# A change to a kernel

A Trainium2 kernel in raw Bass. Each change is traced through the code before it is run; then its result is given, and at the end why.

## The inputs

From the reference program:

~~~python
kernel_name = 'mk_hybrid_d1_jaxref_r8_7b8462'
~~~

The reference program's inputs, by name, type and shape:

~~~text
L0_attn_a_x: float32 [2, 1024, 128]
L0_attn_a_Wq: float32 [128, 1024]
L0_attn_a_Wkv: float32 [128, 128]
L0_attn_a_Wout: float32 [1024, 128]
L0_attn_a_bout: float32 [128]
L0_attn_a_rel_emb: float32 [32, 16]
L0_attn_b_qkv_w: float32 [128, 384]
L0_attn_b_qkv_b: float32 [384]
L0_attn_b_w1_write: float32 [128, 64]
L0_attn_b_w2_write: float32 [128, 64]
L0_attn_b_w1_read: float32 [128, 64]
L0_attn_b_w2_read: float32 [128, 64]
L0_attn_b_kv_geo_w: float32 [128, 256]
L0_attn_b_out_w: float32 [128, 128]
L0_attn_b_out_b: float32 [128]
L0_attn_b_kv_gate: float32 []
L0_attn_b_mem_scale: float32 [16]
L0_attn_b_decay_logits: float32 [16]
L0_ffn_router_w: float32 [128, 8]
L0_ffn_w1: float32 [8, 128, 512]
L0_ffn_b1: float32 [8, 512]
L0_ffn_w2: float32 [8, 512, 128]
L0_ffn_b2: float32 [8, 128]
~~~

## The kernel

This version passes the check below. Parts that the changes do not touch are left out, as marked.

~~~python
import numpy as np
import concourse.bass as bass
from concourse import mybir
from contextlib import ExitStack
F32 = mybir.dt.float32
F32R = mybir.dt.float32r
BF16 = mybir.dt.bfloat16
I32 = mybir.dt.int32
ALU = mybir.AluOpType
ACT = mybir.ActivationFunctionType
AX = mybir.AxisListType
P = 128
BATCH, SEQ, D = 2, 1024, 128
TOK = BATCH * SEQ
TILES = TOK // P
QT = SEQ // P
BANK = 512
BLK = BANK // P
EPS = 1e-5
MASKED = 1e30
A_HEADS, A_DH = 16, 64
# ... lines 22 to 24 left out
B_HEADS, B_DH = 16, 8
GRP = 4
REP = P // (GRP * B_DH)
PAIRS = 21
ROWS = 7 * B_HEADS
E, F, CAP = 8, 512, TOK // 8
FB = F // P
SLOTS = E * CAP
DW = D + 4
class Chain:
    def __init__(self, eng, sem):
        self.eng, self.sem, self.n = eng, sem, 0
    def __call__(self, ins):
        self.n += 1
        ins.then_inc(self.sem, 1)
        self.eng.wait_ge(self.sem, self.n)
class Phase:
    def __init__(self, nc, name):
        self.nc, self.name = nc, name
# ... lines 44 to 46 left out
    def sem(self, name):
        sem = self.ctx.enter_context(self.nc.semaphore(f"{self.name}_{name}"))
        self.used.append(sem)
        return sem
    def psum(self, name, shape):
        return self.ctx.enter_context(self.nc.psum_tensor(f"{self.name}_{name}", shape, F32))
    def sb(self, name, shape, dt=F32):
        return self.ctx.enter_context(self.nc.sbuf_tensor(f"{self.name}_{name}", shape, dt))
    def block(self):
        return self.ctx.enter_context(self.nc.Block())
    def __exit__(self, *a):
# ... lines 58 to 62 left out
            else:
                runs.append(range(n, n + 1))
        for run in runs:
# ... lines 66 to 72 stand in the diff
        self.mean, self.rstd, self.gate = (rows[:, :, D + i] for i in range(1, 4))
# ... lines 74 to 86 stand in the diff
    for i in range(c * BLK):
        nc.tensor.matmul(out, route.ones_bf[:, :], route.mask_bf[:, i:i + 1, :].to_broadcast([P, BLK, E]), start=False, stop=False)
    for s in range(1, BLK):
        ins = nc.tensor.matmul(out[:, s:BLK, :], route.ones_bf[:, :], route.mask_bf[:, c * BLK:(c + 1) * BLK - s, :], start=False, stop=s == BLK - 1)
    return ins
def dispatch(nc, name, X, stats, xn, xnT, ident, router, route, first, xe_dram, sent, loads, out_b=None):
    NC = TILES // BLK
    CHUNKS = range(first, NC)
    with Phase(nc, name) as ph:
        var, rank, best, mask, mask_bf, ex = route.var, route.rank, route.best, route.mask, route.mask_bf, route.ex
        kept, row, m1, m2, m3, m4, found, slot = route.kept, route.row, route.m1, route.m2, route.m3, route.m4, route.found, route.slot
        dev = ph.sb("dev", [P, TILES])
        bank = [ph.psum(f"bank{i}", [P, BANK]) for i in range(NC)]
        logit = [ph.psum(f"logit{i}", [P, BANK // E, E]) for i in range(2)]
        count = [ph.psum(f"count{i}", [P, BANK // E, E]) for i in range(2)]
# ... lines 102 to 108 stand in the diff
        block = ph.block()
        loads(block)
        parts = (range(0, 2 * BLK), range(2 * BLK, TILES)) if first == 0 else tuple(range(c * BLK, (c + 1) * BLK) for c in CHUNKS)
        def nth(c):
            return c - first + 1
        @block.tensor
        def _(pe):
            def turn(c):
                for j in range(BLK):
                    i = c * BLK + j
                    pe.wait_ge(xn_ready, i - first * BLK + 1)
                    ins = nc.tensor.transpose(bank[c][:, j * P:(j + 1) * P], xn[:, i, 0:D], ident[:, :])
                ins.then_inc(turned, 1)
            def logits(c):
                pe.wait_ge(copied, nth(c))
                for i in range(c * BLK, (c + 1) * BLK):
                    at = 1 + (i % QT) * P
                    ins = nc.tensor.matmul(logit[c % 2][:, i, :], xnT[:, i // QT, at:at + P], router[:, :], start=True, stop=True)
                ins.then_inc(routed, 1)
            def counts(c):
                pe.wait_ge(masked, nth(c))
                if c >= first + 2:
                    pe.wait_ge(placed, nth(c) - 2)
                count_places(nc, route, c, count[c % 2][:, 0:BLK, :]).then_inc(counted, 1)
            if first == 0:
                turn(0)
                logits(0)
                counts(0)
                turn(1)
                for c in range(1, NC):
                    logits(c)
# ... lines 140 to 145 stand in the diff
                    for j in range(BLK):
                        ins = nc.tensor.transpose(bank[k][:, j * P:(j + 1) * P], O_all[:, c * BLK + j, :], ident[:, :])
                    ins.then_inc(y_turned, 1)
# ... lines 149 to 158 left out
        def _(act):
            def deviation(k):
                act.wait_ge(var_ready, k + 1)
                rows = slice(parts[k].start, parts[k].stop)
                nc.scalar.activation(dev[:, rows], var[:, rows], ACT.Sqrt).then_inc(dev_ready, 1)
            def copy(c):
                act.wait_ge(turned, nth(c))
                b, at = c // (QT // BLK), 1 + (c % (QT // BLK)) * BANK
                nc.scalar.activation(xnT[:, b, at:at + BANK], bank[c][:, :], ACT.Copy).then_inc(copied, 1)
# ... lines 168 to 174 stand in the diff
                    act.wait_ge(y_turned, k + 1)
                    nc.scalar.activation(oT[k][:, :], bank[k][:, :], ACT.Copy).then_inc(y_moved, 1)
            deviation(0)
            if first:
# ... lines 179 to 187 left out
        def _(dve):
            link = Chain(dve, chain)
            def variance(k):
                for i in parts[k]:
                    ins = nc.vector.bn_aggr(route.moments[:, i, :], stats[:, i, :])
                link(ins)
                rows = slice(parts[k].start, parts[k].stop)
                nc.vector.tensor_scalar(var[:, rows], route.rstd[:, rows], EPS, None, ALU.add).then_inc(var_ready, 1)
            def inverse(k):
                rows = slice(parts[k].start, parts[k].stop)
                dve.wait_ge(dev_ready, k + 1)
                link(nc.vector.reciprocal(route.rstd[:, rows], dev[:, rows]))
            def normal(c):
                for i in range(c * BLK, (c + 1) * BLK):
                    nc.vector.tensor_scalar(xn[:, i, 0:D], X[:, i, :], route.mean[:, i:i + 1], route.rstd[:, i:i + 1],
                                            ALU.subtract, ALU.mult).then_inc(xn_ready, 1)
# ... lines 204 to 215 stand in the diff
                link(nc.vector.tensor_reduce(chunk(m4, c), chunk(ex, c), AX.X, ALU.add))
                link(nc.vector.reciprocal(chunk(m4, c), chunk(m4, c)))
                nc.vector.tensor_tensor(chunk(route.gate, c), chunk(m3, c), chunk(m4, c), ALU.mult)
            def place(c):
# ... lines 220 to 225 left out
                nc.vector.scalar_tensor_tensor(chunk(slot, c), chunk(found, c), -1.0, chunk(route.spare, c), ALU.add, ALU.add).then_inc(placed, 1)
            def add_out(k):
                tiles = slice((first + k) * BLK, (first + k + 1) * BLK)
                dve.wait_ge(y_done, k + 1)
                nc.vector.tensor_tensor(X[:, tiles, :], X[:, tiles, :], bank[k][:, :].rearrange("p (j d) -> p j d", j=BLK), ALU.add).then_inc(summed, 1)
                dve.wait_ge(summed, k + 1)
# ... lines 232 to 238 stand in the diff
            if first == 0:
                inverse(0)
                normal(0)
                variance(1)
# ... lines 243 to 247 left out
                normal(2)
                normal(3)
                for c in range(1, NC):
                    choose(c)
# ... lines 252 to 261 stand in the diff
                    choose(c)
                    weigh(c)
# ... lines 264 to 270 stand in the diff
                send_tiles(nc, range(c * BLK, (c + 1) * BLK), route, xe_dram, sent)
def send_tiles(nc, tiles, route, xe_dram, sent):
# ... lines 273 to 279 stand in the diff
    UNITS = GROUPS * HS
    RING, SLOTS_S, RUN = 4, 3, 3
    QAT, RAT, YAT = 2, 5, 3
# ... lines 283 to 309 left out
    def in_turn(g, j):
        if 0 < g <= GROUPS:
            for i in steps_at(g - 1, j):
                yield "a", (g - 1, i)
                yield "b", (g - 1, i)
            if j == RAT:
                yield "r", g - 1
        if 2 <= g and j == YAT:
# ... lines 318 to 326 stand in the diff
        score = [ph.psum(f"score{i}", [P, 2 * BANK]) for i in range(2)]
        bank = [ph.psum(f"slot{i}", [P, BANK]) for i in range(SLOTS_S)]
        o_ps = ph.psum("o", [P, BANK])
        QS = [QS_0, [ph.sb(f"QS1{c}", [P, BLK, P], F32R) for c in "ab"]]
# ... lines 331 to 333 left out
        R = [ph.sb(f"R{i}", [P, BANK]) for i in range(2)]
        OT = [ph.sb(f"OT{i}", [P, BANK]) for i in range(2)]
        wide = [ph.sb(f"wide{i}", [P, BANK]) for i in range(2)]
        m_far, m_all = ph.sb("m_far", [P, HS]), ph.sb("m_all", [P, HS])
        rowsum, rinv = [ph.sb(f"rowsum{i}", [P, HS]) for i in range(2)], [ph.sb(f"rinv{i}", [P, HS]) for i in range(2)]
        first_done, qk_done, far_done, max_done, exp_done = (ph.sem(n) for n in ("first_done", "qk_done", "far_done", "max_done", "exp_done"))
        slot_filled, moved_a, moved_b = ph.sem("slot_filled"), ph.sem("moved_a"), ph.sem("moved_b")
# ... lines 341 to 346 stand in the diff
        def emptied(u):
            kind, key = kinds[u]
            if kind == "a":
                return moved_a, step_no[key] + 1
            if kind == "b":
                return moved_b, step_no[key] + 1
            if kind == "q":
# ... lines 354 to 360 stand in the diff
                if u >= SLOTS_S:
                    pe.wait_ge(*emptied(u - SLOTS_S))
                return bank[u % SLOTS_S]
            def queries(g):
                b, s = place(g)
                dst = open_slot(slot["q", g])
# ... lines 367 to 371 left out
                ins.then_inc(slot_filled, 1)
# ... lines 373 to 389 left out
            def turn(g, i, half):
                dst = open_slot(slot["ab"[half], (g, i)])
                if i == 0:
                    pe.wait_ge(exp_done, (g + 1) * HS)
                for jj in range(BLK):
                    ins = nc.tensor.transpose(dst[:, jj * P:(jj + 1) * P], probs(g)[:, 2 * jj + half, i * P:(i + 1) * P], ident[:, :])
                ins.then_inc(slot_filled, 1)
# ... lines 397 to 407 left out
            def spread_inverse(g):
                dst = open_slot(slot["r", g])
# ... lines 410 to 413 left out
                ins.then_inc(slot_filled, 1)
            def project(g):
                b, s = place(g)
                dst = open_slot(slot["y", g])
                pe.wait_ge(scaled, g + 1)
                if g == 0:
                    pe.wait_ge(biased, 1)
                for jj in range(BLK):
# ... lines 422 to 427 stand in the diff
                if j == 0 and g >= 2:
                    for i in range((steps(g - 2) - 1) // RUN * RUN, steps(g - 2)):
                        values(g - 2, i)
                if 0 < g <= GROUPS:
# ... lines 432 to 438 left out
                        spread_inverse(g - 1)
                if g >= 2 and j == YAT:
# ... lines 441 to 448 stand in the diff
                b, s = place(g)
                t, nk = g * HS + j, P * steps(g)
# ... lines 451 to 453 left out
                if j == 0 and g in (0, QT):
                    dve.wait_ge(bias_loaded[g // QT], 16)
# ... lines 456 to 477 left out
            def scale_sums(g):
# ... lines 479 to 482 left out
                nc.vector.tensor_tensor(OT[g % 2][:, :], o_ps[:, :], R[g % 2][:, :], ALU.mult).then_inc(scaled, 1)
            def add(g):
                b, s = place(g)
                u = slot["y", g]
                dve.wait_ge(slot_filled, u + 1)
                if s == 0 and tile(g) == 0:
                    dve.wait_ge(biased, b + 1)
                if s:
                    dve.wait_ge(added, g // QT * QT - QT + tile(g) + 1)
                x = X[:, b * QT + tile(g), :]
                nc.vector.tensor_tensor(x, x, bank[u % SLOTS_S][:, 0:P], ALU.add).then_inc(added, 1)
# ... lines 494 to 499 stand in the diff
                if j == 0 and g >= 2:
                    scale_sums(g - 2)
                if 0 < g <= GROUPS:
                    for i in steps_at(g - 1, j):
                        move(g - 1, i)
                    if j == 1:
# ... lines 506 to 511 stand in the diff
                u = slot["q", g]
                act.wait_ge(slot_filled, u + 1)
                if g >= 3:
                    act.wait_ge(queries_ready, 2 * (g - 2))
                nc.scalar.activation(raw[g % 2][:, :], bank[u % SLOTS_S][:, :], ACT.Copy, scale=scale).then_inc(copied, 1)
            def high_queries(g, half):
# ... lines 518 to 521 left out
                nc.scalar.activation(QS[g % 2][half].rearrange("p j q -> p (j q)")[own, :], raw[g % 2][own, :], ACT.Copy).then_inc(high_done, 1)
# ... lines 523 to 543 left out
            for g, j in TICKS:
# ... lines 545 to 551 left out
                        spread_rows(g - 1)
                if g + 1 < GROUPS and j == QAT:
                    copy_queries(g + 1)
# ... lines 555 to 560 stand in the diff
        @block.gpsimd
        def _(pool):
            def split_queries(g):
                for half in range(2):
# ... lines 565 to 568 left out
                    nc.gpsimd.tensor_tensor(q[other, :], raw[g % 2][own, :], q[own, :].bitcast(F32), ALU.subtract).then_inc(queries_ready, 1)
                pool.wait_ge(queries_ready, 2 * g)
            def widen(g):
                pool.wait_ge(inverted, g + 1)
                if g >= 2:
                    pool.wait_ge(slot_filled, slot["r", g - 2] + 1)
# ... lines 575 to 578 left out
            copies(pool, "bias", 0)
            for g in range(GROUPS):
                widen(g)
# ... lines 582 to 587 stand in the diff
                    copies(pool, "bias", 1)
                if g == 3:
                    copies(pool, "lines")
def attention_b(nc, name, QS4, KS4, V9, O_all, ident, hmask, ones_r, later, cols, bias_out, X, stats, w_out, xn, xnT, router, route, keep):
    NG = B_HEADS // GRP
    HALF = BANK // P
    S_STEPS = tuple((qt, c) for qt in range(QT) for c in range(1 + qt // HALF))
    T_STEPS = tuple((c, kt) for c in range(SEQ // BANK) for kt in range((c + 1) * HALF))
    PER = len(S_STEPS)
    GROUPS = BATCH * NG
# ... lines 598 to 600 left out
    RING, SLOTS_S = 4, 3
# ... lines 602 to 632 left out
    slot, opened, by_other = {}, 0, {}
# ... lines 634 to 638 left out
        for kind, k in (("max", turns_max(n)), ("out", turns_out(n))) + BESIDE.get(n, ()):
# ... lines 640 to 644 left out
    with Phase(nc, name) as ph:
        st = ph.psum("st", [P, GRP, BANK])
        bank = [ph.psum(f"slot{i}", [P, BANK]) for i in range(SLOTS_S)]
# ... lines 648 to 652 left out
        both = ph.sb("both", [P, GRP, HALF])
# ... lines 654 to 656 left out
        slot_filled, slot_free = ph.sem("slot_filled"), ph.sem("slot_free")
        joined, high, max_ready = ph.sem("joined"), ph.sem("high"), ph.sem("max_ready")
        shift_ready = ph.sem("shift_ready")
        st_done, exp_done, masked = ph.sem("st_done"), ph.sem("exp_done"), ph.sem("masked")
        pv_done, out_ready, inverted = ph.sem("pv_done"), ph.sem("out_ready"), ph.sem("inverted")
        oT = [xnT[:, 1, 1 + i * BANK:1 + (i + 1) * BANK] for i in range(2)]
        half, slope = ph.sb("half", [P, QT]), ph.sb("slope", [P, QT])
        x_biased, oT_ready, summed, var_ready, guessed = (ph.sem(n) for n in ("x_biased", "oT_ready", "summed", "var_ready", "guessed"))
        xn_ready, xnT_ready, ranked, exped, marked, placed, chain = (ph.sem(n) for n in ("xn_ready", "xnT_ready", "ranked", "exped", "marked", "placed", "chain"))
# ... lines 666 to 679 left out
        def place(m):
            G = m // PER
# ... lines 682 to 684 left out
            def open_slot(u):
                if u >= SLOTS_S:
                    pe.wait_ge(*emptied(u - SLOTS_S))
                return bank[u % SLOTS_S]
# ... lines 689 to 698 left out
            def turn_normal(c):
                pe.wait_ge(xn_ready, c + 1)
                turn(slot["xt", c], xn[:, c * BLK:(c + 1) * BLK, 0:D])
            def logits(c):
                dst = open_slot(slot["logit", c])
                pe.wait_ge(xnT_ready, c + 1)
                for j in range(BLK):
                    at = 1 + c * BANK + j * P
                    ins = nc.tensor.matmul(dst[:, j * E:(j + 1) * E], xnT[:, 0, at:at + P], router[:, :], start=True, stop=True)
                ins.then_inc(slot_filled, 1)
            def counts(c):
                dst = open_slot(slot["count", c])
                pe.wait_ge(marked, c + 1)
                count_places(nc, route, c, dst[:, 0:BLK * E].rearrange("p (t e) -> p t e", e=E)).then_inc(slot_filled, 1)
# ... lines 713 to 760 left out
            def turn(u, blocks):
                dst = open_slot(u)
                for j in range(HALF):
                    ins = nc.tensor.transpose(dst[:, j * P:(j + 1) * P], blocks[:, j, :], ident[:, :])
                ins.then_inc(slot_filled, 1)
# ... lines 766 to 793 left out
        def _(dve):
# ... lines 795 to 808 left out
            def finish_max(m):
                half = half_of(m)
                G = m // PER
                h = halves_before[m]
                dve.wait_ge(*emptied(slot["s", m, GRP - 1]))
                found = least[G % 2][:, 0, :, half * HALF:(half + 1) * HALF]
                if half:
                    nc.vector.tensor_tensor(both[:, :, :], found, least[G % 2][:, 1, :, HALF:], ALU.min).then_inc(joined, 1)
                    dve.wait_ge(joined, G + 1)
                    found = both[:, :, :]
                found = found.rearrange("p a q -> p q a")
                dst = cols[G % 2][:, half * HALF:(half + 1) * HALF, :].rearrange("p q (a r) -> p q a r", a=GRP)
# ... lines 821 to 832 left out
            def normalize(k):
# ... lines 834 to 837 left out
                got = bank[u % SLOTS_S][:, :].rearrange("p (j a r) -> p j a r", j=HALF, a=GRP)
# ... lines 839 to 842 left out
                dst = O_all[:, at:at + HALF, g * GRP * B_DH:(g + 1) * GRP * B_DH].rearrange("p j (a d) -> p j a d", a=GRP)
# ... lines 844 to 846 left out
            def add_out(c):
# ... lines 848 to 856 left out
            def variance():
                for i in range(QT):
                    ins = nc.vector.bn_aggr(route.moments[:, i, :], stats[:, i, :])
                link(ins)
                nc.vector.memset(half[:, :], -0.5)
                nc.vector.tensor_scalar(route.token[:, :], route.spare[:, :], -(SLOTS + 1.0), None, ALU.add)
                nc.vector.tensor_scalar(route.var[:, 0:QT], route.rstd[:, 0:QT], EPS, None, ALU.add).then_inc(var_ready, 1)
            def inverse():
                r = route.rstd[:, 0:QT]
                dve.wait_ge(guessed, 1)
                for _ in range(2):
                    link(nc.vector.tensor_tensor(slope[:, :], r, route.var[:, 0:QT], ALU.mult))
                    link(nc.vector.scalar_tensor_tensor(slope[:, :], slope[:, :], -0.5, r, ALU.mult, ALU.mult))
                    link(nc.vector.scalar_tensor_tensor(r, slope[:, :], 1.5, r, ALU.add, ALU.mult))
            def normal(c):
                for i in range(c * BLK, (c + 1) * BLK):
                    ins = nc.vector.tensor_scalar(xn[:, i, 0:D], X[:, i, :], route.mean[:, i:i + 1], route.rstd[:, i:i + 1], ALU.subtract, ALU.mult)
                ins.then_inc(xn_ready, 1)
            def choose(c):
                u = slot["logit", c]
                got = bank[u % SLOTS_S][:, 0:BLK * E].rearrange("p (t e) -> p t e", e=E)
# ... lines 878 to 889 stand in the diff
                kept, row, total = chunk(route.kept, c), chunk(route.row, c), chunk(route.m4, c)
                dve.wait_ge(exped, c + 1)
                nc.vector.tensor_reduce(chunk(route.m3, c), chunk(route.ex, c), AX.X, ALU.max)
                link(nc.vector.tensor_reduce(total, chunk(route.ex, c), AX.X, ALU.add))
                link(nc.vector.reciprocal(total, total))
                nc.vector.tensor_tensor(chunk(route.gate, c), chunk(route.m3, c), total, ALU.mult)
                dve.wait_ge(slot_filled, u + 1)
# ... lines 897 to 926 left out
        def _(act):
# ... lines 928 to 934 left out
            for n in range(0, STEPS + 1):
# ... lines 936 to 944 left out
                for kind, c in BESIDE.get(n, ()):
                    if kind in ("ot", "xt"):
                        u = slot[kind, c]
                        act.wait_ge(slot_filled, u + 1)
                        dst = oT[c][:, :] if kind == "ot" else xnT[:, 0, 1 + c * BANK:1 + (c + 1) * BANK]
# ... lines 950 to 954 left out
        def _(sp):
# ... lines 956 to 958 left out
        def _(pool):
# ... lines 960 to 985 left out
def opening(nc, t, X, token, xn, xnT, tab, col, wkv, rel, g_sb, by_dist_dram, bias_near, upper_bf, ones_bf, KH, KL, Vd, wqa, raw, QS,
            wq_loaded, expand, expanded, load_bias):
    NC = TILES // BLK
    ident = col["ident"]
    lo, hi = COLS["bucket"]
    with Phase(nc, "open") as ph:
        stats, mv = ph.sb("stats", [P, TILES, 6]), ph.sb("mv", [P, TILES, 2])
        var, dev, rstd = ph.sb("var", [P, TILES]), ph.sb("dev", [P, TILES]), ph.sb("rstd", [P, TILES])
        g_ps = ph.psum("g", [P, BANK])
        bank = [ph.psum(f"bank{i}", [P, BANK]) for i in range(2)]
# ... lines 996 to 1001 left out
        chain, var_ready, dev_ready = ph.sem("chain"), ph.sem("var_ready"), ph.sem("dev_ready")
        xn_ready, turned, copied = ph.sem("xn_ready"), ph.sem("turned"), ph.sem("copied")
# ... lines 1004 to 1039 left out
            def turn(c):
                if c >= 2:
                    pe.wait_ge(copied, c - 1)
                for j in range(BLK):
                    i = c * BLK + j
                    pe.wait_ge(xn_ready, i + 1)
                    ins = nc.tensor.transpose(bank[c % 2][:, j * P:(j + 1) * P], xn[:, i, 0:D], ident[:, :])
                ins.then_inc(turned, 1)
# ... lines 1048 to 1127 left out
            def inverse(b):
                dve.wait_ge(dev_ready, b + 1)
                link(nc.vector.reciprocal(rstd[:, tiles(b)], dev[:, tiles(b)]))
            def normal(c):
                for i in range(c * BLK, (c + 1) * BLK):
                    nc.vector.tensor_scalar(xn[:, i, 0:D], X[:, i, :], mv[:, i, 0:1], rstd[:, i:i + 1],
                                            ALU.subtract, ALU.mult).then_inc(xn_ready, 1)
# ... lines 1135 to 1161 left out
            nc.vector.tensor_scalar(xn[:, :, D].bitcast(I32), col["spare"], -1.0, None, ALU.add)
            nc.vector.tensor_copy(token, col["token"])
            nc.vector.tensor_copy(ones_bf[:, :], col["ones"])
def experts(nc, name, route, b1T, w1, w2, b2, weights, sent, xe_dram, ident, stored, keep, rows_out, last_row, fetch):
    with Phase(nc, name) as ph:
        RING = 2
# ... lines 1168 to 1176 left out
        relu_act, relu_dve, y_done, biased, ye_ready = (ph.sem(n) for n in ("relu_act", "relu_dve", "y_done", "biased", "ye_ready"))
# ... lines 1178 to 1203 left out
            def turn(e):
                if e >= RING:
                    pe.wait_ge(xeT_ready, e - RING + 1)
                for c in range(2):
                    pe.wait_ge(normed, 2 * e + c + 1)
                    ins = nc.tensor.transpose(t_ps[e % RING][:, c * P:(c + 1) * P], xen[e % RING][:, c, :], ident[:, :])
                ins.then_inc(turned, 1)
# ... lines 1211 to 1264 left out
            def normal(e):
                dve.wait_ge(xe_ready[e], 16)
                if e >= RING:
                    dve.wait_ge(turned, e - RING + 1)
                for c in range(2):
                    x = xe[:, 2 * e + c, :]
                    nc.vector.tensor_scalar(xen[e % RING][:, c, :], x[:, 0:D], x[:, D + 1:D + 2], x[:, D + 2:D + 3],
                                            ALU.subtract, ALU.mult).then_inc(normed, 1)
# ... lines 1273 to 1322 left out
        bank = [ph.psum(f"bank{i}", [P, BANK]) for i in range(NB)]
        acc, flip = ph.psum("acc", [P, BANK]), ph.psum("flip", [P, BATCH, BLK, 64])
        g_done, g_moved, chain = ph.sem("g_done"), ph.sem("g_moved"), ph.sem("chain")
# ... lines 1326 to 1332 left out
        var, dev, rstd = ph.sb("var", [P, TILES]), ph.sb("dev", [P, TILES]), ph.sb("rstd", [P, TILES])
        var_ready, dev_ready = ph.sem("var_ready"), ph.sem("dev_ready")
        xn_ready, x_turned, copied = ph.sem("xn_ready"), ph.sem("x_turned"), ph.sem("copied")
# ... lines 1336 to 1340 left out
        key = [L_room[:, (2 * NK + i) * D:(2 * NK + i + 1) * D].rearrange("p (h d) -> p h d", h=H) for i in range(NK)]
# ... lines 1342 to 1582 left out
            def variance(b):
                for i in range(b * QT, (b + 1) * QT):
                    ins = nc.vector.bn_aggr(mv[:, i, :], stats[:, i, :])
                link(ins)
                tiles = slice(b * QT, (b + 1) * QT)
                nc.vector.tensor_scalar(var[:, tiles], mv[:, tiles, 1], EPS, None, ALU.add).then_inc(var_ready, 1)
            def inverse(b):
                tiles = slice(b * QT, (b + 1) * QT)
                dve.wait_ge(dev_ready, b + 1)
                link(nc.vector.reciprocal(rstd[:, tiles], dev[:, tiles]))
            def normal(c):
                for i in range(c * BLK, (c + 1) * BLK):
                    nc.vector.tensor_scalar(xn[:, i, 0:D], X[:, i, :], mv[:, i, 0:1], rstd[:, i:i + 1],
                                            ALU.subtract, ALU.mult).then_inc(xn_ready, 1)
# ... lines 1597 to 1664 left out
            def weigh(b):
                dve.wait_ge(scaled_read, b + 1)
                dve.wait_ge(flipped, b + 1)
                nc.vector.tensor_tensor(z[:, b * QT:(b + 1) * QT, :].rearrange("p (c j) h -> p c j h", c=2),
                                        flip[:, b, :, :].rearrange("p j (c k) -> p c j k", c=2)[:, :, :, 0:H],
                                        inv[:, b, 1, :, :].rearrange("p (c j) h -> p c j h", c=2), ALU.mult).then_inc(nz, 1)
# ... lines 1671 to 1750 left out
COLS, at = {}, 0
for key, width in (("ident", P), ("upper", P), ("ones", P), ("window", P), ("prio", TILES * E), ("spare_e", TILES * E),
                   ("spare", TILES), ("token", TILES), ("sel", 3 * 32), ("hmask", GRP), ("qscale", 2), ("bucket", BIAS_M)):
# ... lines 1754 to 1766 left out
    put("prio", np.tile(E - np.arange(E), (P, TILES)))
# ... lines 1768 to 1795 left out
def build(nc, t, out):
    ctx = ExitStack()
    with ctx:
        def sb(name, shape, dt=F32):
            return ctx.enter_context(nc.sbuf_tensor(name, shape, dt))
        def dram(name, shape):
            return nc.dram_tensor(name, shape, F32, kind="Internal")
        rows, xn, xnT = sb("rows", [P, TILES, DW]), sb("xn", [P, TILES, DW]), sb("xnT", [P, BATCH, SEQ + 1])
        X = rows[:, :, 0:D]
        tab = sb("tab", [P, TABLE_W])
        col = {k: tab[:, lo:hi] for k, (lo, hi) in COLS.items()}
        ident = col["ident"]
        upper_bf, ones_bf = sb("upper_bf", [P, P], BF16), sb("ones_bf", [P, P], BF16)
        wkv = sb("wkv", [P, 2, 2, A_DH])
        woa, bouta = sb("woa", [P, A_HEADS * A_DH // P, D]), sb("bouta", [P, D])
        router, b1T = sb("router", [P, E]), sb("b1T", [P, FB, E])
# ... lines 1812 to 1816 left out
        slot = sb("slot", [P, TILES], I32)
        stats = sb("stats", [P, TILES, 6])
        bias_dram = dram("bias_by_query_and_key", [A_HEADS * P, BIAS_W])
        by_dist_dram = dram("bias_by_distance", [B_HEADS, BIAS_M])
        xe_dram, moved = [dram(f"to_experts{k}", [SLOTS + TOK, DW]) for k in range(2)], dram("moved", [SLOTS + TOK, D])
        def row(a, n, offset=0):
            return bass.AP(tensor=a.tensor, offset=offset, ap=[[0, P], [1, n]])
        attn = ExitStack()
        KH, KL = (attn.enter_context(nc.sbuf_tensor(n, [P, TOK], F32R)) for n in ("KH", "KL"))
        Vd = attn.enter_context(nc.sbuf_tensor("Vd", [P, TILES, P], F32))
        wqa = attn.enter_context(nc.sbuf_tensor("wqa", [P, A_HEADS * A_DH], F32))
        bias_near = attn.enter_context(nc.sbuf_tensor("bias_near", [P, A_HEADS, BANK], F32))
        ph = attn.enter_context(Phase(nc, "setup"))
        rel = ph.sb("rel", [BUCKETS + 1, A_HEADS])
        g_sb = ph.sb("g_sb", [A_HEADS, BIAS_M])
        zfill, late, small, out_loaded = (ph.sem(n) for n in ("zfill", "late", "small", "out_loaded"))
        wq_loaded, bias_loaded = ph.sem("wq_loaded"), [ph.sem(f"bias_loaded{i}") for i in range(2)]
        expanded = [ph.sem(f"expanded{i}") for i in range(2)]
        biased, cleared = ph.sem("biased"), ph.sem("cleared")
        LATE = 8 + 4
        routing = ctx.enter_context(Phase(nc, "routing"))
        sent, stored = ([routing.sem(f"{n}{k}") for k in range(2)] for n in ("sent", "stored"))
# ... lines 1839 to 1853 left out
        def last_loads(block, first_batch_done):
            @block.sync
            def _(sp):
# ... lines 1857 to 1886 left out
        def copies(pool, what, b=None):
# ... lines 1888 to 1908 left out
                pool.wait_ge(cleared, 8)
        raw_0 = attn.enter_context(nc.sbuf_tensor("raw_0", [P, BANK], F32))
# ... lines 1911 to 1918 stand in the diff
                weights = [w.sem(f"expert{e}") for e in range(E)]
                def loads(block):
                    @block.sync
                    def _(sp):
                        for e in range(E):
                            sp.dma_start(w1[:, e, :], t["w1"][e]).then_inc(weights[e], 16)
                            sp.dma_start(w2[:, e, :, :], t["w2"][e].rearrange("(f p) d -> p f d", p=P)).then_inc(weights[e], 16)
                            sp.dma_start(b2[:, e, :], row(t["b2"], D, e * D)).then_inc(weights[e], 16)
# ... lines 1927 to 1938 stand in the diff
            later = a.enter_context(nc.sbuf_tensor("later", [P, BANK], F32))
            cols = [a.enter_context(nc.sbuf_tensor(f"cols{i}", [P, QT, P], F32)) for i in range(2)]
            QS4 = a.enter_context(nc.sbuf_tensor("QS4", [P, B_HEADS // GRP, TOK], F32R))
            with nc.sbuf_tensor("q_rest", [P, B_HEADS // GRP, TOK], F32) as q_rest:
                pass
            KS4 = a.enter_context(nc.sbuf_tensor("KS4", [P, B_HEADS // GRP, TOK], F32R))
            room = a.enter_context(nc.sbuf_tensor("room", [P, 2 * TILES * PAIRS * B_HEADS], F32))
# ... lines 1946 to 1959 left out
def kernel(**inputs):
# ... lines 1961 to 1964 left out
    for name, a in list(inputs.items()) + [("table", tables())]:
        a = np.ascontiguousarray(a).reshape(np.shape(a) or (1,))
        key = f"in_{name}_dram"
# ... lines 1968 to 1976 left out
~~~

## The check

Each version is built for the chip and then run in the instruction-level simulator with its race detector on. The run must end, and the outputs must be finite and agree with the reference within bounds. A version can fail by a data race, a semaphore race, a deadlock, NaN or inf, wrong values, a read of memory that it has not written, or a refusal by the build. The simulator fills memory that was never written with NaN and refuses most reads of bytes that still belong to an earlier tile. The race detector takes semaphore waits and drains, with what follows from them, as order. Queue order serves between TensorE's matmuls and transposes, except in the row-tile case below; on another engine it does not order a compute instruction's write after an earlier compute instruction's read, whatever the distance. It also counts as data races, when nothing orders them, two engines on one PSUM bank and 32-partition quadrant, reads included; two matmuls from different row tiles of one tiling mode into one bank and quadrant; and two Pool instructions in which different Q7 cores both read or both write the same 16 partitions, the cores being counted from each operand's start partition. A wait on an engine's compute instruction covers its earlier compute instructions. Most reads of SBUF or PSUM bytes last written under another tensor's name are refused, padding included.

## Change 1, to the kernel above

~~~diff
--- before.py
+++ after.py
@@ -66,7 +66,7 @@
             self.nc.sync.sem_clear(run)
         return out
 class Routing:
-    def __init__(self, room, consts, slot, rows):
+    def __init__(self, room, consts, slot, rows, mask_bf):
         self.upper, self.ones_bf, self.prio, self.spare_e, self.spare = consts
         self.slot, self.rows = slot, rows
         self.token, self.moments = rows[:, :, D].bitcast(I32), rows[:, :, D + 1:D + 3]
@@ -74,13 +74,12 @@
         TE = TILES * E
         self.rank, self.best, self.mask, self.kept, self.row, self.ex = (room[:, i * TE:(i + 1) * TE].rearrange("p (t e) -> p t e", e=E)
                                                                          for i in range(6))
+        self.mask_bf = mask_bf
         at = 6 * TE
-        self.mask_bf = room[:, at:at + TE // 2].bitcast(BF16).rearrange("p (t e) -> p t e", e=E)
-        at += TE // 2
         self.var, self.m1, self.m2, self.m3, self.m4, self.found = (room[:, at + i * TILES:at + (i + 1) * TILES] for i in range(6))
 def chunk(x, c):
     return x[:, c * BLK:(c + 1) * BLK]
-def wide(x):
+def wide_e(x):
     return x.unsqueeze(2).to_broadcast([P, BLK, E])
 def count_places(nc, route, c, out):
     nc.tensor.matmul(out, route.upper[:, :], chunk(route.mask_bf, c), start=True, stop=False)
@@ -102,7 +101,7 @@
         chain, var_ready, dev_ready = ph.sem("chain"), ph.sem("var_ready"), ph.sem("dev_ready")
         xn_ready, turned, copied, routed = ph.sem("xn_ready"), ph.sem("turned"), ph.sem("copied"), ph.sem("routed")
         masked, counted, placed, ranked, exped = (ph.sem(n) for n in ("masked", "counted", "placed", "ranked", "exped"))
-        if first:
+        if out_b is not None:
             oT = [xnT[:, 0, 1 + i * BANK:1 + (i + 1) * BANK] for i in range(NC - first)]
             y_turned, y_moved, y_done, summed, warm = (ph.sem(n) for n in ("y_turned", "y_moved", "y_done", "summed", "warm"))
             warmth = ph.sb("warmth", [P, 1])
@@ -140,6 +139,13 @@
                     if c + 1 < NC:
                         turn(c + 1)
                     counts(c)
+            elif out_b is None:
+                turn(first)
+                logits(first)
+                turn(first + 1)
+                counts(first)
+                logits(first + 1)
+                counts(first + 1)
             else:
                 w_out, O_all = out_b, xn[:, :, 0:D]
                 for k, c in enumerate(CHUNKS):
@@ -168,7 +174,7 @@
             def exponential(c):
                 act.wait_ge(ranked, nth(c))
                 nc.scalar.activation(chunk(ex, c), chunk(rank, c), ACT.Exp).then_inc(exped, 1)
-            if first:
+            if out_b is not None:
                 act.wait_ge(warm, 1)
                 nc.scalar.activation(warmth[:, :], warmth[:, :], ACT.Sqrt)
                 for k in range(NC - first):
@@ -204,12 +210,12 @@
             def choose(c):
                 dve.wait_ge(routed, nth(c))
                 link(nc.vector.tensor_reduce(chunk(m1, c), chunk(logit[c % 2], c), AX.X, ALU.max))
-                nc.vector.tensor_tensor(chunk(rank, c), chunk(logit[c % 2], c), wide(chunk(m1, c)), ALU.subtract).then_inc(ranked, 1)
+                nc.vector.tensor_tensor(chunk(rank, c), chunk(logit[c % 2], c), wide_e(chunk(m1, c)), ALU.subtract).then_inc(ranked, 1)
                 dve.wait_ge(ranked, nth(c))
                 link(nc.vector.scalar_tensor_tensor(chunk(best, c), chunk(rank, c), 0.0, chunk(route.prio, c), ALU.is_equal, ALU.mult))
                 link(nc.vector.tensor_reduce(chunk(m2, c), chunk(best, c), AX.X, ALU.max))
-                nc.vector.tensor_tensor(chunk(mask_bf, c), chunk(best, c), wide(chunk(m2, c)), ALU.is_equal).then_inc(masked, 1)
-                link(nc.vector.tensor_tensor(chunk(mask, c), chunk(best, c), wide(chunk(m2, c)), ALU.is_equal))
+                nc.vector.tensor_tensor(chunk(mask_bf, c), chunk(best, c), wide_e(chunk(m2, c)), ALU.is_equal).then_inc(masked, 1)
+                link(nc.vector.tensor_tensor(chunk(mask, c), chunk(best, c), wide_e(chunk(m2, c)), ALU.is_equal))
             def weigh(c):
                 dve.wait_ge(exped, nth(c))
                 nc.vector.tensor_reduce(chunk(m3, c), chunk(ex, c), AX.X, ALU.max)
@@ -232,7 +238,7 @@
                 for i in range(tiles.start, tiles.stop):
                     ins = nc.vector.bn_stats(stats[:, i, :], X[:, i, :])
                 link(ins)
-            if first:
+            if out_b is not None:
                 nc.vector.memset(warmth[:, :], 1.0).then_inc(warm, 1)
                 add_out(0)
             variance(0)
@@ -252,10 +258,13 @@
                     weigh(c)
                     place(c)
             else:
+                if out_b is None:
+                    variance(1)
                 inverse(0)
                 normal(first)
-                add_out(1)
-                variance(1)
+                if out_b is not None:
+                    add_out(1)
+                    variance(1)
                 inverse(1)
                 normal(first + 1)
                 for c in CHUNKS:
@@ -264,7 +273,7 @@
                     place(c)
         @block.gpsimd
         def _(pool):
-            if first:
+            if out_b is not None:
                 send_tiles(nc, range(0, first * BLK), route, xe_dram, sent)
             for c in CHUNKS:
                 pool.wait_ge(placed, nth(c))
@@ -273,7 +282,7 @@
     for i in tiles:
         nc.gpsimd.indirect_dma_start(out=xe_dram[:, :], out_offset=bass.IndirectOffsetOnAxis(ap=route.slot[:, i:i + 1], axis=0),
                                      in_=route.rows[:, i, :], in_offset=None).then_inc(sent, 16)
-def attention_a(nc, name, xnT, wq, KH, KL, Vd, bias_near, woa, X, stats, ident, raw_0, QS_0, bias_loaded, biased, copies, beside):
+def attention_a(nc, name, xnT, wq, KH, KL, Vd, bias_near, woa, X, stats, ident, raw_0, QS_0, bias_loaded, biased, copies, beside, xn, router, route, xe_dram, sent, loaded):
     HS = 8
     SETS = BATCH * A_HEADS // HS
     GROUPS = SETS * QT
@@ -318,9 +327,12 @@
             yield "y", g - 2
         if g + 1 < GROUPS and j == QAT:
             yield "q", g + 1
+    G0 = GROUPS // 2 + 2
+    EARLY = {(G0 + 1, 5): ("xt", 0), (G0 + 2, 1): ("logit", 0), (G0 + 2, 3): ("xt", 1), (G0 + 2, 6): ("logit", 1),
+             (G0 + 3, 1): ("count", 0), (G0 + 3, 5): ("count", 1)}
     slot, kinds = {}, []
     for t in TICKS:
-        for kind, key in in_turn(*t):
+        for kind, key in list(in_turn(*t)) + ([EARLY[t]] if t in EARLY else []):
             slot[kind, key] = len(kinds)
             kinds.append((kind, key))
     with Phase(nc, name) as ph:
@@ -341,6 +353,9 @@
         copied, high_done, queries_ready = ph.sem("copied"), ph.sem("high_done"), ph.sem("queries_ready")
         inverted, widened, spread = (ph.sem(n) for n in ("inverted", "widened", "spread"))
         summed, scaled, added = (ph.sem(n) for n in ("summed", "scaled", "added"))
+        half_power, slope = ph.sb("half_power", [P, QT]), ph.sb("slope", [P, QT])
+        var_ready, guessed, xn_ready, xnT_ready = (ph.sem(n) for n in ("var_ready", "guessed", "xn_ready", "xnT_ready"))
+        ranked, exped, marked, placed, chain = (ph.sem(n) for n in ("ranked", "exped", "marked", "placed", "chain"))
         block = ph.block()
         def probs(g):
             return prob[g % 2]
@@ -354,7 +369,9 @@
                 return copied, key
             if kind == "r":
                 return spread, key + 1
-            return added, key + 1
+            if kind == "y":
+                return added, key + 1
+            return {"xt": xnT_ready, "logit": ranked, "count": placed}[kind], key + 1
         @block.tensor
         def _(pe):
             def open_slot(u):
@@ -422,6 +439,26 @@
                     ins = nc.tensor.matmul(dst[:, 0:P], OT[g % 2][:, jj * P:(jj + 1) * P], woa[:, s * BLK + jj, :],
                                            start=jj == 0, stop=jj == BLK - 1)
                 ins.then_inc(slot_filled, 1)
+            def turn_normal(c):
+                dst = open_slot(slot["xt", c])
+                pe.wait_ge(xn_ready, (c + 1) * BLK)
+                for i in range(BLK):
+                    ins = nc.tensor.transpose(dst[:, i * P:(i + 1) * P], xn[:, c * BLK + i, 0:D], ident[:, :])
+                ins.then_inc(slot_filled, 1)
+            def logits(c):
+                dst = open_slot(slot["logit", c])
+                pe.wait_ge(xnT_ready, c + 1)
+                if c == 0:
+                    loaded(pe)
+                for i in range(BLK):
+                    at = 1 + c * BANK + i * P
+                    ins = nc.tensor.matmul(dst[:, i * E:(i + 1) * E], xnT[:, 0, at:at + P], router[:, :], start=True, stop=True)
+                ins.then_inc(slot_filled, 1)
+            def counts(c):
+                dst = open_slot(slot["count", c])
+                pe.wait_ge(marked, c + 1)
+                count_places(nc, route, c, dst[:, 0:BLK * E].rearrange("p (t e) -> p t e", e=E)).then_inc(slot_filled, 1)
+            route_products = {"xt": turn_normal, "logit": logits, "count": counts}
             for g, j in TICKS:
                 if g < GROUPS:
                     scores(g, j)
@@ -441,8 +478,12 @@
                     project(g - 2)
                 if g + 1 < GROUPS and j == QAT:
                     queries(g + 1)
+                if (g, j) in EARLY:
+                    kind, c = EARLY[g, j]
+                    route_products[kind](c)
         @block.vector
         def _(dve):
+            link = Chain(dve, chain)
             far_no = {t: i for i, t in enumerate(t for t in range(UNITS) if near_cols(t // HS) < P * steps(t // HS))}
             two_no = {t: i for i, t in enumerate(t for t in range(UNITS) if P * steps(t // HS) > BANK)}
             def row_max(g, j):
@@ -494,6 +535,55 @@
                 if s:
                     dve.wait_ge(added, g + 1)
                     nc.vector.bn_stats(stats[:, b * QT + tile(g), :], x)
+            def variance():
+                dve.wait_ge(added, GROUPS // 2)
+                for i in range(QT):
+                    ins = nc.vector.bn_aggr(route.moments[:, i, :], stats[:, i, :])
+                link(ins)
+                nc.vector.memset(half_power[:, :], -0.5)
+                nc.vector.tensor_scalar(route.var[:, 0:QT], route.rstd[:, 0:QT], EPS, None, ALU.add).then_inc(var_ready, 1)
+            def inverse():
+                r = route.rstd[:, 0:QT]
+                dve.wait_ge(guessed, 1)
+                for _ in range(2):
+                    link(nc.vector.tensor_tensor(slope[:, :], r, route.var[:, 0:QT], ALU.mult))
+                    link(nc.vector.scalar_tensor_tensor(slope[:, :], slope[:, :], -0.5, r, ALU.mult, ALU.mult))
+                    link(nc.vector.scalar_tensor_tensor(r, slope[:, :], 1.5, r, ALU.add, ALU.mult))
+            def normal(i):
+                if i == 0:
+                    loaded(dve)
+                nc.vector.tensor_scalar(xn[:, i, 0:D], X[:, i, :], route.mean[:, i:i + 1], route.rstd[:, i:i + 1],
+                                        ALU.subtract, ALU.mult).then_inc(xn_ready, 1)
+            def choose(c):
+                u = slot["logit", c]
+                got = bank[u % SLOTS_S][:, 0:BLK * E].rearrange("p (t e) -> p t e", e=E)
+                rank, best = chunk(route.rank, c), chunk(route.best, c)
+                dve.wait_ge(slot_filled, u + 1)
+                link(nc.vector.tensor_reduce(chunk(route.m1, c), got, AX.X, ALU.max))
+                nc.vector.tensor_tensor(rank, got, wide_e(chunk(route.m1, c)), ALU.subtract).then_inc(ranked, 1)
+                dve.wait_ge(ranked, c + 1)
+                link(nc.vector.scalar_tensor_tensor(best, rank, 0.0, chunk(route.prio, c), ALU.is_equal, ALU.mult))
+                link(nc.vector.tensor_reduce(chunk(route.m2, c), best, AX.X, ALU.max))
+                nc.vector.tensor_tensor(chunk(route.mask_bf, c), best, wide_e(chunk(route.m2, c)), ALU.is_equal).then_inc(marked, 1)
+                link(nc.vector.tensor_tensor(chunk(route.mask, c), best, wide_e(chunk(route.m2, c)), ALU.is_equal))
+            def weigh(c):
+                total = chunk(route.m4, c)
+                dve.wait_ge(exped, c + 1)
+                nc.vector.tensor_reduce(chunk(route.m3, c), chunk(route.ex, c), AX.X, ALU.max)
+                link(nc.vector.tensor_reduce(total, chunk(route.ex, c), AX.X, ALU.add))
+                link(nc.vector.reciprocal(total, total))
+                nc.vector.tensor_tensor(chunk(route.gate, c), chunk(route.m3, c), total, ALU.mult)
+            def place_tokens(c):
+                u = slot["count", c]
+                got = bank[u % SLOTS_S][:, 0:BLK * E].rearrange("p (t e) -> p t e", e=E)
+                kept, row = chunk(route.kept, c), chunk(route.row, c)
+                dve.wait_ge(slot_filled, u + 1)
+                nc.vector.scalar_tensor_tensor(kept, got, float(CAP), chunk(route.mask, c), ALU.is_le, ALU.mult)
+                link(nc.vector.tensor_tensor(row, got, chunk(route.spare_e, c), ALU.subtract))
+                link(nc.vector.tensor_tensor(row, row, kept, ALU.mult))
+                link(nc.vector.tensor_reduce(chunk(route.found, c), row, AX.X, ALU.add))
+                nc.vector.scalar_tensor_tensor(chunk(route.slot, c), chunk(route.found, c), -1.0, chunk(route.spare, c), ALU.add, ALU.add
+                                               ).then_inc(placed, 1)
             for g, j in TICKS:
                 if g < GROUPS:
                     row_max(g, j)
@@ -506,6 +596,19 @@
                         invert(g - 1)
                 if g >= 2 and j == YAT:
                     add(g - 2)
+                if (g, j) == (G0, 1):
+                    variance()
+                if (g, j) == (G0, 6):
+                    inverse()
+                if g == G0 + 1:
+                    normal(j)
+                if (g, j) in EARLY:
+                    kind, c = EARLY[g, j]
+                    if kind == "logit":
+                        choose(c)
+                    if kind == "count":
+                        weigh(c)
+                        place_tokens(c)
         @block.scalar
         def _(act):
             def copy_queries(g):
@@ -555,6 +658,15 @@
                 for half in range(2):
                     if g + 1 < GROUPS and j == QAT + 1 + half:
                         high_queries(g + 1, half)
+                if (g, j) in EARLY:
+                    kind, c = EARLY[g, j]
+                    if kind == "xt":
+                        u = slot["xt", c]
+                        act.wait_ge(slot_filled, u + 1)
+                        nc.scalar.activation(xnT[:, 0, 1 + c * BANK:1 + (c + 1) * BANK], bank[u % SLOTS_S][:, :], ACT.Copy).then_inc(xnT_ready, 1)
+                    if kind == "count":
+                        act.wait_ge(ranked, c + 1)
+                        nc.scalar.activation(chunk(route.ex, c), chunk(route.rank, c), ACT.Exp).then_inc(exped, 1)
         def first_batch_done(sp):
             sp.wait_ge(added, GROUPS // 2)
         beside(block, first_batch_done)
@@ -582,6 +694,14 @@
                 if g + 2 < GROUPS:
                     pool.wait_ge(widened, g + 1)
                     split_queries(g + 2)
+                if g == G0 - 1:
+                    pool.wait_ge(var_ready, 1)
+                    nc.gpsimd.tensor_tensor(route.rstd[:, 0:QT], route.var[:, 0:QT], half_power[:, :], ALU.pow).then_inc(guessed, 1)
+                if G0 + 4 <= g < G0 + 8:
+                    at = 2 * (g - G0 - 4)
+                    if at == 0:
+                        pool.wait_ge(placed, QT // BLK)
+                    send_tiles(nc, range(at, at + 2), route, xe_dram, sent)
                 if g == 0:
                     copies(pool, "weights")
                 if g == 2:
@@ -878,12 +998,12 @@
                 rank, best = chunk(route.rank, c), chunk(route.best, c)
                 dve.wait_ge(slot_filled, u + 1)
                 link(nc.vector.tensor_reduce(chunk(route.m1, c), got, AX.X, ALU.max))
-                nc.vector.tensor_tensor(rank, got, wide(chunk(route.m1, c)), ALU.subtract).then_inc(ranked, 1)
+                nc.vector.tensor_tensor(rank, got, wide_e(chunk(route.m1, c)), ALU.subtract).then_inc(ranked, 1)
                 dve.wait_ge(ranked, c + 1)
                 link(nc.vector.scalar_tensor_tensor(best, rank, 0.0, chunk(route.prio, c), ALU.is_equal, ALU.mult))
                 link(nc.vector.tensor_reduce(chunk(route.m2, c), best, AX.X, ALU.max))
-                nc.vector.tensor_tensor(chunk(route.mask_bf, c), best, wide(chunk(route.m2, c)), ALU.is_equal).then_inc(marked, 1)
-                link(nc.vector.tensor_tensor(chunk(route.mask, c), best, wide(chunk(route.m2, c)), ALU.is_equal))
+                nc.vector.tensor_tensor(chunk(route.mask_bf, c), best, wide_e(chunk(route.m2, c)), ALU.is_equal).then_inc(marked, 1)
+                link(nc.vector.tensor_tensor(chunk(route.mask, c), best, wide_e(chunk(route.m2, c)), ALU.is_equal))
             def place_tokens(c):
                 u = slot["count", c]
                 got = bank[u % SLOTS_S][:, 0:BLK * E].rearrange("p (t e) -> p t e", e=E)
@@ -1911,8 +2031,6 @@
         QS_0 = [attn.enter_context(nc.sbuf_tensor(f"QS_0{c}", [P, BLK, P], F32R)) for c in "ab"]
         opening(nc, t, X, rows[:, :, D].bitcast(I32), xn, xnT, tab, col, wkv, rel, g_sb, by_dist_dram, bias_near, upper_bf, ones_bf, KH, KL, Vd, wqa, raw_0, QS_0,
                 wq_loaded, expand, expanded, load_bias)
-        consts = (upper_bf, ones_bf) + tuple(col[k].rearrange("p (t e) -> p t e", t=TILES) for k in ("prio", "spare_e")) + (col["spare"],)
-        route = Routing(woa[:, :, :].rearrange("p j d -> p (j d)"), consts, slot, rows)
         def moe(name, k, first, rows_out, last_row=None, fetch=None, out_b=None):
             with Phase(nc, name + "_weights") as w:
                 w1, w2, b2 = w.sb("w1", [P, E, F]), w.sb("w2", [P, E, FB, D]), w.sb("b2", [P, E, D])
@@ -1927,12 +2045,20 @@
                 dispatch(nc, name + "_ln", X, stats, xn, xnT, ident, router, route, first, xe_dram[k], sent[k], loads, out_b)
                 experts(nc, name + "_experts", route, b1T, w1, w2, b2, weights, sent[k], xe_dram[k], ident, stored[k],
                         lambda sp: keep_rows(sp, k, 1), rows_out, last_row, fetch)
+        mask_bf = wkv[:, 0, 0, :].bitcast(BF16).rearrange("p (t e) -> p t e", e=E)
+        consts = (upper_bf, ones_bf) + tuple(col[k].rearrange("p (t e) -> p t e", t=TILES) for k in ("prio", "spare_e")) + (col["spare"],)
+        route = Routing(woa[:, :, :].rearrange("p j d -> p (j d)"), consts, slot, rows, mask_bf)
+        route_0 = Routing(Vd[:, 0:QT, :].rearrange("p t d -> p (t d)"), consts, slot, rows, mask_bf)
+        def loaded(engine):
+            engine.wait_ge(zfill, 32)
+            engine.wait_ge(late, 16 * LATE)
         with attn:
-            attention_a(nc, "attn_a", xnT, wqa, KH, KL, Vd, bias_near, woa, X, stats, ident, raw_0, QS_0, bias_loaded, biased, copies, last_loads)
+            attention_a(nc, "attn_a", xnT, wqa, KH, KL, Vd, bias_near, woa, X, stats, ident, raw_0, QS_0, bias_loaded, biased, copies, last_loads,
+                        xn, router, route_0, xe_dram[0], sent[0], loaded)
         def fetch(sp):
             for c in range(TILES // BLK):
                 sp.dma_start(X[:, c * BLK:(c + 1) * BLK, :], by_row[:, c * BLK:(c + 1) * BLK, :]).then_inc(fetched[c], 16)
-        moe("moe1", 0, 0, moved[:, :], fetch=fetch)
+        moe("moe1", 0, QT // BLK, moved[:, :], fetch=fetch)
         with ExitStack() as a:
             gate_b = a.enter_context(nc.sbuf_tensor("gate_b", [P, TILES, B_HEADS], F32))
             ones_r = a.enter_context(nc.sbuf_tensor("ones_r", [P, P], F32R))
~~~

### Trace

1. Hunks in order.
- `Routing` takes `mask_bf` from outside. The room shrinks to six TE blocks plus six TILES blocks.
- The function `wide` becomes `wide_e`.
- `dispatch` switches several tests from `first` to `out_b is not None` and gains a tensor branch for `first=2, out_b=None`. Its vector branch reorders `variance(1)`, and its Pool sends of tiles 0..7 are conditional.
- `attention_a` gains six slot users (`xt`, `logit`, `count`, each for c=0,1), two SBUF tensors, nine semaphores, and work on all engines but sync from about G0.
- `attention_b` only gets the rename.
- `build` puts `mask_bf` in `wkv`, `route` in `woa` and `route_0` in `Vd[:, 0:QT, :]`. It adds `loaded`, and `moe1` starts at chunk 2.

2. Sizes. TE = 16*8 = 128, so the room is 6*128 + 6*16 = 864 fp32. `Vd[:, 0:QT, :]` holds 8*128 = 1024, and `woa` holds 8*128 = 1024. `wkv[:, 0, 0, :]` is 64 fp32, which is 128 bf16 = 16*8. All fit. `half_power` and `slope` add 32 bytes each.

3. Names. `attention_a` has a local list `wide`, which would shadow the old helper; its new code calls `wide_e`. Its local `place(g)` is kept apart by `place_tokens`, and `slot` is the dictionary while the tensor is reached as `route.slot`. The new `inverse` does not touch `invert`. No clash shows.

4. Group numbers. SETS = 2*16/8 = 4, GROUPS = 32 and G0 = 18. Batch 0 is groups 0..15. The last batch 0 `values(15, ..)` runs at tick (17,0), and `add(15)` runs at (17,3).

5. May the vector engine overwrite batch 0's values in `Vd` at (18,1)? `variance` writes `route.var` there. `add(15)` waited for `slot_filled` of slot y15, whose `project(15)` follows every `values(15)` on the tensor queue. A wait on an engine's compute instruction covers its earlier compute instructions, so those reads are done. ScalarE's write of `route.ex` follows `ranked`, later still.

6. Is `bn_stats` of tile(15) ordered before `bn_aggr`? `dve.wait_ge(added, GROUPS // 2)` waits for the add, which comes before that `bn_stats`, so this wait alone does not cover it. The vector skill page says a same-engine read-after-write needs more than the DRAIN.
At (18,1) `steps_at(17, 1)` drives a move of group 17. The turn with i=0 has `pe.wait_ge(exp_done, (g + 1) * HS)`, which is 144. That needs the exponential of unit (17,7), which needs `max_done` from a vector instruction after `bn_stats`. The move, or the inversion at j==1, waits for what follows from it before `variance`, which is called at the end of tick (18,1). The body of `steps_at` is left out. Even so, `invert(17)` needs row sums from ScalarE that are produced after those maxima. The chain closes it.

7. The rstd relay. `link(ins)` orders the aggregates, then `memset` and `tensor_scalar(...).then_inc(var_ready)` follow. Pool waits `var_ready` 1, which covers the memset and the read of rstd, then overwrites rstd. The vector engine waits `guessed`, and each of the three Newton operations is linked. The operands of `pow` are all SBUF, so GPSIMD may take them. The update is r*(1.5 - 0.5*var*r*r), which is correct.

8. Deadlock around `guessed`? Pool reaches g=17 after `widen(17)` (`inverted` 18, issued before `variance` in tick (18,1)) and `split_queries(19)`. The latter needs `copy_queries(19)` at (18,2) and `high_queries(19, ..)` at (18,3) and (18,4). The vector engine blocks only at (18,6), after `row_max(18,6)`. ScalarE's ticks up to (18,4) need only earlier work. No cycle.

9. Normals. `normal(j)` in group 19 increments `xn_ready` to 1..8. `xt` 0 at (19,5) needs 4, given by j=3. `xt` 1 at (20,3) needs 8, given at (19,7). `logits(0)` at (20,1) needs `xnT_ready` 1 from ScalarE's (19,5), and `logits(1)` at (20,6) needs 2 from (20,3). `counts(0)` at (21,1) needs `marked` 1 from (20,1), and `counts(1)` at (21,5) needs 2 from (20,6).

10. Slot order. The planner appends the early entry after `in_turn`; TensorE runs it last in the tick. At (19,5) that is after `r` 18, and at (20,3) after `y` 18. Each new product increments `slot_filled` once, so u+1 stays right. Releases are `xnT_ready`, `ranked` and `placed`, each value c+1, on the last reader of the bank. In `choose`, `got` is not read after the rank subtraction. In `place_tokens`, the `found`, `row` and `kept` work precedes `placed`.

11. Could `weigh(0)` lock at (21,1)? The vector engine waits `exped` 1. ScalarE needs the unit (21,0) exponentials first, hence `row_max(21,0)`, already issued, and then `ranked` 1 from (20,1). `invert(20)` also precedes the wait. `counts(0)` opens its slot on an earlier user, `logit` 1, freed by `ranked` 2 from (20,6). Closed.

12. Write-after-read within the vector engine. `row` is rewritten after a link. `slope` and `r` are rewritten after links. `best` is only read after its own link. `kept` is covered by the link after it. Chunks 0 and 1 do not overlap.

13. Old readers of `xn` and `xnT`. Batch 0 queries end with `queries(15)`; ScalarE's write to `xnT[:, 0, ...]` waits for a later TensorE product, so it is safe. `xn` columns 0:D were read by `opening` in an earlier block. Any DMA that uses `xn` or loads `router` is covered by `loaded`: `zfill` 32 and `late` 16*12 before `normal(0)` and before the first logits. The issuing lines are left out, so whether all 12 are issued in time cannot be seen. `first_batch_done` needs only `added` 16, already met at (17,3).

14. Sends. Pool at g=22 waits `placed` 2, due at (21,5), then sends two tiles at each of g = 22..25, which is tiles 0..7. Gate, mean, rstd and X are ordered before `placed` on the vector engine. `loaded(dve)` precedes it too, so cleared DRAM rows are ordered by the same chain. `moe1` sends the remaining 8 tiles: 8*16 + 8*16 = 256, the old total. `sent` belongs to `routing` and survives the phase's clear.

15. `dispatch` for `moe1`: parts are 8..11 and 12..15. Vector: variance 0 and 1, inverse 0, normal 2, inverse 1, normal 3, then choose, weigh, place for 2 and 3. TensorE: turn 2, logits 2, turn 3, counts 2, logits 3, counts 3. `xn_ready` runs 1..8 and i - 8 + 1 matches. `oT`, `warm` and `y_moved` are created and used only with `out_b`. ScalarE's `if first:` tail is left out. It already serves a vector order of inverse(0), normal(2), inverse(1), normal(3), which is unchanged, and having `var_ready` 2 earlier cannot hurt it.

16. `counts(2)` reads `mask_bf` chunks 0 and 1. They were written through `wkv` in `attention_a` and read through `wkv`, the same name, and `wkv` outlives `attn`. With the mask in `Vd` this read would have failed. No printed line reloads `wkv` after `opening`. `route` and `route_0` share `rows` and `slot`, so gates and slots of batch 0 persist. Chunks 0 and 1 of the other fields are not read in `dispatch` for chunks 2 and 3.

17. Weighing. No fault was found. The riskiest new access is `variance` and the routing scratch in `Vd` while attention still runs. It is closed by `dve.wait_ge(slot_filled, u + 1)` in `add(15)`, with the exponential chain for `bn_stats`. What remains is the hidden loads behind `late` and `wkv`. The forecast is a pass.

Verdict before the run: it passes the check (chance of passing: 80 in 100).

### Result

The version failed with a data race.

~~~text
RaceCondition: Serialization hazard (Pool instruction with Q7 core 4 reading SBUF partitions 64-79 then Pool instruction with Q7 core 0 reading SBUF partitions 64-79): the earlier instruction completes at semaphore $111 >= 32 and engine Pool has only waited for $111 >= 0 when the current instruction issues; two Q7 cores both reading, or both writing, the same 16 SBUF partitions at the same time can corrupt data and hang the Pool engine (seen on trn2 hardware). Make the Pool engine wait for the earlier instruction's completion before it issues the current one.
Earlier instruction:
I-7975 :  PL DMACopy out=[dt.float32@to_experts0_set:[[132, 4096], [1, 132]]] in=[dt.float32@rows_set+132:[[2112, 128], [1, 132]], dt.int32@slot_set+1:[[16, 128], [1, 1]], R[Pool_last_index_7973]] queue=qPoolDynamic mode=Copy oob_is_err=True cce_op=AluOpType.bypass single_packet=False ant_dge_precooked=False  update:S[routing_sent0]+=16
Current instruction:
I-7985 :  PL TensorTensor wait:S[attn_a_queries_ready]>=49 out=[dt.float32r@attn_a_QS1b_set:[[512, 64], [1, 512]]] in=[dt.float32@attn_a_raw1_set+32768:[[512, 64], [1, 512]], dt.float32@attn_a_QS1b_set+32768:[[512, 64], [1, 512]]] op=AluOpType.subtract  update:S[attn_a_queries_ready]++1
~~~

## Trying a fix

The message pairs two Pool instructions. I-7975 is the indirect send of tile 1 (`rows_set+132`, `slot_set+1`), issued at `g == G0 + 4`, 22; core 4 serves partitions 64-79. I-7985 is the subtract of `split_queries(25)`, issued at g=23. Its operands `raw1` and `QS1b` start at 32768/512 = partition 64, so core 0 reads 64-79. The waits on `widened` and `queries_ready` order Pool's compute, not a DMA: completion of tiles 0 and 1 is `sent` >= 32, and Pool waited for 0. The added `send_tiles` inside the attention loop set this off. Pool must await every pair before another split: 32, 64, 96, 128. Waiting directly after `send_tiles` also covers the next `widen`, whose body is left out, and mends all four printed send positions.

~~~diff
--- before.py
+++ after.py
@@ -703,4 +703,5 @@
                         pool.wait_ge(placed, QT // BLK)
                     send_tiles(nc, range(at, at + 2), route, xe_dram, sent)
+                    pool.wait_ge(sent, 16 * (at + 2))
                 if g == 0:
                     copies(pool, "weights")
~~~

At g = 22..25 `at` is 0, 2, 4, 6, so the waits equal all the increments issued so far, and later sends are ordered after them. The DMAs need nothing further from Pool, so no cycle arises. In the reverse direction, `split_queries` already ends in a wait on `queries_ready`, and `pow` is covered by `widened`. Counts and space are unchanged. The remaining risk is a later fault in `moe1`, started at chunk 2, whose ScalarE tail is left out. Chance of passing: 77 in 100.

The patched version passed the check.

The run confirms that waiting for each pair of sends removes the reported race and that no later fault in `moe1` fails the check; the patched version was not run on a chip. The patch cures the fault, because the four waits take in all eight DMAs before another split. It gives up the overlap of each pair with the next `widen`. No printed line shows another place to mend.

## Why change 1 failed

By the message, this indirect Pool DMA counts here as a Pool instruction until its completion semaphore is waited for; the check states the two-core rule. Before the change, `moe1` sent these tiles in `dispatch`, whose printed Pool block holds no compute. The two-core hazard is real on trn2. Whether this DMA's cores really read `rows` is unclear: the Trainium skill's DMA page has Q7 cores build descriptors and SDMA engines move the data. The message lists both `rows` and `slot` as inputs of the DMA and does not say which of them core 4 reads.

The trace in hindsight. Step 14 went wrong. It checked `send_tiles` only for data readiness and the total of 256, and never compared the DMAs with Pool's next instruction. Step 1 recorded only work on all engines but sync from about G0, and the Pool compute around the sends, `nc.gpsimd.tensor_tensor(q[other, :], raw[g % 2][own, :], ...)` and `widen`, was not examined for the partitions it reads. The printed code shows operands sliced by `own`, whose definition is left out, and no wait on `sent` between. The check states that cores are counted from each operand's start partition. That this indirect Pool DMA counts is visible only from the message, but the missing wait was visible.

Step 7 likewise tested `pow` for legality and data only; there the waits on `queries_ready` and `widened` keep the cores apart. Step 6's inversion argument leans on a row-sum chain whose lines are not printed. The patched version shows no race there, which bears only on the simulator.

Step 10 is inexact on `placed`: its instruction reads `found` and `route.spare`, not the bank, and the release is safe because a wait on an engine's compute instruction covers its earlier compute instructions. Step 8's wait chain held in the run. Step 17's riskiest access was the wrong place.

To carry over. When indirect Pool DMAs are moved among Pool compute, count the Q7 cores from each compute operand's start partition. Where a different core would also read, or also write, the same 16 partitions, check that Pool has a wait for the DMA's completion semaphore or an explicit drain before that compute instruction, besides checking that the data is ready.
